# A change to a kernel

A Trainium2 kernel in raw Bass for eight cores. Each change is traced through the code before it is run; then its result is given, and at the end why.

## The inputs

From the reference program:

~~~python
kernel_name = 'mk_seq_postln_d1_jaxref_r8_d8bcbc'
_drawn_inputs = setup_inputs
def setup_inputs(seed: int=0):
    np.random.seed(seed)
    _w = jnp.asarray
    def _L0_attn_setup():
        import jax, jax.numpy as jnp
        import numpy as np
        NUM_HEADS = 16
        key = jax.random.key(seed)
        ks = jax.random.split(key, 5)
        B, S, D = (2, 256, 128)
        q = jax.random.normal(ks[0], (B, S, D), dtype=jnp.float32)
        k = jax.random.normal(ks[1], (B, S, D), dtype=jnp.float32)
        v = jax.random.normal(ks[2], (B, S, D), dtype=jnp.float32)
        in_w = jax.random.normal(ks[3], (3 * D, D), dtype=jnp.float32) * 0.02
        qkv_bias = jnp.zeros((3 * D,), dtype=jnp.float32)
        out_w = jax.random.normal(ks[4], (D, D), dtype=jnp.float32) * 0.02
        out_b = jnp.zeros((D,), dtype=jnp.float32)
        return {'q': q, 'k': k, 'v': v, 'in_w': in_w, 'qkv_bias': qkv_bias, 'out_w': out_w, 'out_b': out_b}
    _L0_attn_in = _L0_attn_setup()
    def _L0_ffn_setup():
        import jax, jax.numpy as jnp
        import numpy as np
        DIM = 128
        HIDDEN = 384
        SCALE = 1.0 / 127.0
        def _dequant(w_int, dtype):
            return w_int.astype(dtype) * jnp.asarray(SCALE, dtype)
        key = jax.random.key(seed)
        k_x, k_g, k_u, k_d = jax.random.split(key, 4)
        x = jax.random.normal(k_x, (4, 256, DIM), dtype=jnp.float32)
        w_gate = jax.random.randint(k_g, (HIDDEN, DIM), -127, 128, dtype=jnp.int32)
        w_up = jax.random.randint(k_u, (HIDDEN, DIM), -127, 128, dtype=jnp.int32)
        w_down = jax.random.randint(k_d, (DIM, HIDDEN), -127, 128, dtype=jnp.int32)
        return {'x': x, 'w_gate': w_gate, 'w_up': w_up, 'w_down': w_down}
    _L0_ffn_in = _L0_ffn_setup()
    _d = {'L0_attn_q': _L0_attn_in['q'], 'L0_attn_k': _L0_attn_in['k'], 'L0_attn_v': _L0_attn_in['v'], 'L0_attn_in_w': _L0_attn_in['in_w'], 'L0_attn_qkv_bias': _L0_attn_in['qkv_bias'], 'L0_attn_out_w': _L0_attn_in['out_w'], 'L0_attn_out_b': _L0_attn_in['out_b'], 'L0_ffn_w_gate': _L0_ffn_in['w_gate'], 'L0_ffn_w_up': _L0_ffn_in['w_up'], 'L0_ffn_w_down': _L0_ffn_in['w_down']}
    _x0 = _d['L0_attn_q']
    _d['L0_attn_q'] = jax.random.normal(jax.random.fold_in(jax.random.key(seed), 1), (8, 512, 128), dtype=_x0.dtype)
    del _x0
    return _d
def setup_inputs(seed=0):
    import zlib
    import numpy as np
    out = dict(_drawn_inputs(seed))
    spreads = {'L0_attn_qkv_bias': (0.0, 0.1), 'L0_attn_out_b': (0.0, 0.1)}
    factors = {'L0_attn_in_w': 8.0}
    for name, (base, spread) in spreads.items():
        noise = np.random.default_rng([zlib.crc32(name.encode()), seed]).standard_normal(out[name].shape)
        drawn = base * np.exp(spread * noise) if base else spread * noise
        out[name] = jnp.asarray(drawn.astype(out[name].dtype))
    for name, factor in factors.items():
        out[name] = (out[name] * factor).astype(out[name].dtype)
    return out
~~~

## The kernel

This version passes the check below.

~~~python
from contextlib import ExitStack
import numpy as np
import concourse.bass as bass
from concourse import mybir
from concourse.bass_utils import run_bass_kernel_spmd
ALU = mybir.AluOpType
ACT = mybir.ActivationFunctionType
AX = mybir.AxisListType
F32 = mybir.dt.float32
BF16 = mybir.dt.bfloat16
I32 = mybir.dt.int32
NCORES = 8
P = 128
S = 512
D = 128
H = 16
HD = D // H
HID = 384
C = HID // P
J = 4
G = H // J
HALVES = 2
HALF = S // HALVES
NT = HALF // P
KT = S // P
UNITS = HALVES * G
TILES = NT * J
PAIRS = H // 2
SLOTS = 8
SHIFT_SLOTS = 2
Q_PART, K_PART = (0, 0, 0, 1, 1, 2), (0, 1, 2, 0, 1, 0)
Q_SLOT, K_SLOT = (2, 5, 7), (2, 3, 4)
PARTS = 3
HEAD_ROWS = HD * SLOTS
SHIFT_ROWS = 2 * TILES
OROWS = 32
BANKS = 3
LEAD, GROWTH = 12, 4
DIRECT = 0, UNITS - 1
GATE_STEPS = ((UNITS - 2, 7), (UNITS - 1, 0), (UNITS - 1, 1))
TANH_STEPS = ((UNITS - 1, 1), (UNITS - 1, 2), (UNITS - 1, 4))
EPS = 1e-5
WEIGHT_SCALE = 1.0 / 127.0
SCORE_SCALE = 1.0 / float(HD) ** 0.5
TWO_ONES = float(np.uint32(0x3F803F80).view(np.float32))
WQ, WK, BIAS_Q, BIAS_K, ONES, FIRST = 0, P, 2 * P, 2 * P + 1, 2 * P + 2, 2 * P + 3
WV, WO, V_BIAS, IDENT, O_BIAS, LATER = 0, P, 2 * P, 3 * P, 4 * P, 4 * P + 1
def build_program():
    nc = bass.Bass("TRN2", target_bir_lowering=False)
    first_in = nc.dram_tensor("first_in", [P, FIRST], F32, kind="ExternalInput").ap()
    xT_in = nc.dram_tensor("xT_in", [P, S], F32, kind="ExternalInput").ap()
    later_in = nc.dram_tensor("later_in", [P, LATER], F32, kind="ExternalInput").ap()
    pick_in = nc.dram_tensor("pick_in", [P, 2, 2, PARTS, P], BF16, kind="ExternalInput").ap()
    ffn_in = nc.dram_tensor("ffn_in", [P, 3, HID], I32, kind="ExternalInput").ap()
    out = nc.dram_tensor("out", [S, D], F32, kind="ExternalOutput").ap()
    out_rows = out.rearrange("(h t p) d -> h p t d", h=HALVES, p=P)
    with ExitStack() as ctx:
        def sb(name, shape, dt=F32):
            return ctx.enter_context(nc.sbuf_tensor(name, shape, dt))
        def sem(name):
            return ctx.enter_context(nc.semaphore(name))
        first = sb("first", [P, FIRST])
        xT = sb("xT", [P, S])
        later = sb("later", [P, LATER])
        pick = sb("pick", [P, 2, 2, PARTS, P], BF16)
        w_int = sb("w_int", [P, 3, HID], I32)
        w_ffn = sb("w_ffn", [P, 3, HID])
        eps = sb("eps", [P, NT])
        minus_half = sb("minus_half", [P, NT])
        q_rest, k_rest = sb("q_rest", [P, S]), sb("k_rest", [P, S])
        q_parts, k_parts = sb("q_parts", [P, SLOTS, S], BF16), sb("k_parts", [P, SLOTS, S], BF16)
        q_stack = sb("q_stack", [P, HALVES, G, 2, HALF], BF16)
        k_stack = sb("k_stack", [P, PAIRS, S], BF16)
        warm = sb("warm", [P, S], BF16)
        primer = sb("primer", [P, 1])
        v_rows = sb("v_rows", [P, KT, P])
        v_ones = sb("v_ones", [P, G, KT, J, OROWS])
        neg_max = sb("neg_max", [P, 2, 2, TILES // 2])
        ident_bf = sb("ident_bf", [P, P], BF16)
        max_parts = sb("max_parts", [P, 2, 2, 2, TILES // 2], BF16)
        max_spread = sb("max_spread", [P, TILES // 2, P], BF16)
        shift_parts = sb("shift_parts", [SHIFT_ROWS, 2, P], BF16)
        probs = sb("probs", [P, 2, J, S])
        o_raw = sb("o_raw", [P, 2, HALF])
        recip = sb("recip", [P, 2, NT, J])
        o_rows = sb("o_rows", [P, HALVES, NT, P])
        oT = sb("oT", [P, HALVES, HALF])
        xT_biased = sb("xT_biased", [P, S])
        x1, result = (sb(name, [P, HALVES, NT, P]) for name in ("x1", "result"))
        norm1, norm2 = ([sb(f"{name}{k}", [P, HALVES, NT, *width]) for name, width in
                         (("stats", (6,)), ("mean_var", (2,)), ("var_eps", ()), ("rstd", ()))] for k in (1, 2))
        x1T = sb("x1T", [P, HALVES, HALF])
        tanh, gated = sb("tanh", [P, C, HALF]), sb("gated", [P, C, HALF])
        hidden = sb("hidden", [P, HALVES, C, HALF])
        ps_a = ctx.enter_context(nc.psum_tensor("ps_a", [P, BANKS, S], F32))
        ps_b = ctx.enter_context(nc.psum_tensor("ps_b", [P, BANKS, S], F32))
        ps_o = ctx.enter_context(nc.psum_tensor("ps_o", [P, S], F32))
        ps_m = ctx.enter_context(nc.psum_tensor("ps_m", [P, S], F32))
        first_loaded, xT_loaded, later_loaded = sem("first_loaded"), sem("xT_loaded"), sem("later_loaded")
        pick_loaded = sem("pick_loaded")
        ffn_loaded = sem("ffn_loaded")
        warm_set = sem("warm_set")
        slots_set, ones_set, const_set = sem("slots_set"), sem("ones_set"), sem("const_set")
        q_made, k_made, v_made = sem("q_made"), sem("k_made"), sem("v_made")
        q_first, k_first = sem("q_first"), sem("k_first")
        q_rested, k_rested = sem("q_rested"), sem("k_rested")
        q_second, k_second = sem("q_second"), sem("k_second")
        q_split, k_split = sem("q_split"), sem("k_split")
        q_late_split, q_late_repeated = sem("q_late_split"), sem("q_late_repeated")
        q_repeated, k_repeated = sem("q_repeated"), sem("k_repeated")
        q_picked, k_picked = sem("q_picked"), sem("k_picked")
        q_stacked, k_stacked = sem("q_stacked"), [sem(f"k_stacked{p}") for p in range(2)]
        q_filled = [[sem(f"q_filled{half}_{p}") for p in range(PAIRS)] for half in range(HALVES)]
        k_filled = [sem(f"k_filled{p}") for p in range(PAIRS)]
        shift_filled = [sem(f"shift_filled{u}") for u in range(UNITS)]
        v_kept, v_filled = sem("v_kept"), sem("v_filled")
        w_scaled, x_bias_added = sem("w_scaled"), sem("x_bias_added")
        a_scored, a_reduced = sem("a_scored"), sem("a_reduced")
        max_split, shift_turned, shift_kept = sem("max_split"), sem("shift_turned"), sem("shift_kept")
        ident_made, spread_set = sem("ident_made"), sem("spread_set")
        b_scored, exp_done, pv_done = sem("b_scored"), sem("exp_done"), sem("pv_done")
        o_kept, o_turned, recip_made, o_rows_made = sem("o_kept"), sem("o_turned"), sem("recip_made"), sem("o_rows_made")
        rows_turned, rows_kept, out_made = sem("rows_turned"), sem("rows_kept"), sem("out_made")
        stats1, stats2, mv1, mv2 = sem("stats1"), sem("stats2"), sem("mv1"), sem("mv2")
        var1, var2, rstd1, rstd2 = sem("var1"), sem("var2"), sem("rstd1"), sem("rstd2")
        x1_made, x1T_made, x1T_kept = sem("x1_made"), sem("x1T_made"), sem("x1T_kept")
        gate_made, up_made, tanh_done = sem("gate_made"), sem("up_made"), sem("tanh_done")
        gated_done, hidden_done, down_made = sem("gated_done"), sem("hidden_done"), sem("down_made")
        result_made, stored = sem("result_made"), sem("stored")
        ident = later[:, IDENT:IDENT + P]
        y1 = ((ps_a[:, 0, 0:P], ps_a[:, 1, 0:P]), (ps_m[:, 0:P], ps_o[:, 0:P]))
        y2 = ps_a[:, 0, 0:P], ps_a[:, 1, 0:P]
        up_banks = ps_o, ps_m, ps_a[:, 2, :]
        def place(u):
            return divmod(u, G)
        def head(g, j):
            return (J * g + j) // 2, j % 2
        def scored_by(m):
            return min(UNITS * TILES, LEAD + m + min(m, GROWTH))
        block = ctx.enter_context(nc.Block())
        @block.sync
        def _(sp):
            sp.dma_start(first[:, :], first_in).then_inc(first_loaded, 16)
            sp.dma_start(pick[:, :, :, :, :], pick_in).then_inc(pick_loaded, 16)
            sp.dma_start(later[:, :], later_in).then_inc(later_loaded, 16)
            sp.dma_start(w_int[:, :, :], ffn_in).then_inc(ffn_loaded, 16)
            def fill_q(half, p):
                sp.dma_start(q_stack[:, half, p // 2, p % 2, :],
                             q_parts[2 * HD * p:2 * HD * (p + 1), :, HALF * half:HALF * (half + 1)]
                             ).then_inc(q_filled[half][p], 16)
            def fill_k(p):
                sp.dma_start(k_stack[:, p, :], k_parts[2 * HD * p:2 * HD * (p + 1), :, :]).then_inc(k_filled[p], 16)
            def fill_shift(u):
                half, g = place(u)
                sp.wait_ge(shift_kept, u)
                for hh in range(2):
                    row = HEAD_ROWS * hh
                    sp.dma_start(q_stack[row:row + SHIFT_SLOTS, half, g, :, :].rearrange("c j s -> c (j s)"),
                                 shift_parts[TILES * hh:TILES * (hh + 1), u % 2, :]).then_inc(shift_filled[u], 16)
            sp.wait_ge(slots_set, 2)
            for p in range(2, PAIRS):
                if p == 2:
                    sp.wait_ge(k_repeated, 2)
                    sp.wait_ge(k_split, 2)
                fill_k(p)
                if p == 2:
                    sp.wait_ge(q_repeated, 2)
                    sp.wait_ge(q_split, 1)
                fill_q(0, p)
            fill_shift(1)
            sp.wait_ge(q_late_repeated, 2)
            sp.wait_ge(q_late_split, 1)
            for g in range(G):
                fill_q(1, 2 * g)
                fill_q(1, 2 * g + 1)
                fill_shift(g + 2)
            fill_shift(2 * G - 2)
            for half in range(HALVES):
                sp.wait_ge(result_made, half + 1)
                sp.dma_start(out_rows[half], result[:, half, :, :]).then_inc(stored, 16)
            sp.wait_ge(stored, 16 * HALVES)
        @block.tensor
        def _(pe):
            pe.wait_ge(warm_set, 1)
            def keep_warm_in(bank, count):
                for _ in range(count):
                    pe.matmul(bank, warm[:, 0:P], warm[:, :], start=True, stop=True)
            keep_warm_in(ps_a[:, 0, :], 8)
            pe.wait_ge(first_loaded, 16)
            pe.wait_ge(xT_loaded, 16)
            cols = [slice(HALF * n, HALF * (n + 1)) for n in range(2)]
            for n in range(2):
                pe.matmul(ps_b[:, n, 0:HALF], first[:, WK:WK + P], xT[:, cols[n]], start=True, stop=True
                          ).then_inc(k_made, 1)
            for n, bank in enumerate((ps_b[:, 2, :], ps_o)):
                pe.matmul(bank[:, 0:HALF], first[:, WQ:WQ + P], xT[:, cols[n]], start=True, stop=True
                          ).then_inc(q_made, 1)
            pe.wait_ge(pick_loaded, 16)
            for part, ready in enumerate((k_first, k_second, k_split)):
                pe.wait_ge(ready, 2)
                for p in range(2):
                    last = pe.matmul(ps_a[:, 2 * p, :], pick[:, 1, p, part, :], k_parts[:, K_SLOT[part], :],
                                     start=(part == 0), stop=(part == PARTS - 1))
            last.then_inc(k_picked, 1)
            for ready in (q_first, q_second, q_split):
                pe.wait_ge(ready, 1)
            for p in range(2):
                for part in range(PARTS):
                    last = pe.matmul(ps_a[:, 1, cols[p]], pick[:, 0, p, part, :],
                                     q_parts[:, Q_SLOT[part], cols[0]],
                                     start=(part == 0), stop=(part == PARTS - 1))
            last.then_inc(q_picked, 1)
            pe.wait_ge(later_loaded, 16)
            for t in range(KT):
                last = pe.matmul(ps_m[:, t * P:(t + 1) * P], xT[:, t * P:(t + 1) * P], later[:, WV:WV + P],
                                 start=True, stop=True)
            last.then_inc(v_made, 1)
            def score_a(n):
                u, a = divmod(n, TILES)
                (half, g), (t, j) = place(u), divmod(a, J)
                p, hh = head(g, j)
                rows = slice(HEAD_ROWS * hh, HEAD_ROWS * (hh + 1))
                if n < BANKS:
                    pe.wait_ge(k_stacked[p], 1)
                    pe.wait_ge(q_stacked, 1)
                elif u > 0 and t == 0 and j % 2 == 0:
                    pe.wait_ge(q_filled[half][p], 16)
                    if half == 0:
                        pe.wait_ge(k_filled[p], 16)
                if n >= BANKS:
                    pe.wait_ge(a_reduced, n - BANKS + 1)
                pe.matmul(ps_a[:, n % BANKS, :], q_stack[rows, half, g, j // 2, P * t:P * (t + 1)],
                          k_stack[rows, p, :], start=True, stop=True).then_inc(a_scored, 1)
            def score_b(m):
                u, b = divmod(m, TILES)
                (half, g), (kp, j) = place(u), divmod(b, J)
                p, hh = head(g, j)
                rows = slice(HEAD_ROWS * hh, HEAD_ROWS * (hh + 1))
                if b == 0:
                    pe.wait_ge(shift_filled[u], 2 if u in DIRECT else 32)
                if m >= BANKS:
                    pe.wait_ge(exp_done, m - BANKS + 1)
                else:
                    pe.wait_ge(*((k_rested, 1), (k_rested, 2), (q_rested, 1))[m])
                for i in range(2):
                    k0 = P * (2 * kp + i)
                    last = pe.matmul(ps_b[:, m % BANKS, HALF * i:HALF * (i + 1)], k_stack[rows, p, k0:k0 + P],
                                     q_stack[rows, half, g, j // 2, :], start=True, stop=True)
                last.then_inc(b_scored, 1)
            def weigh_values(u, kt):
                half, g = place(u)
                kp, i = divmod(kt, 2)
                if i == 0:
                    pe.wait_ge(exp_done, TILES * u + J * (kp + 1))
                if kt == 0:
                    pe.wait_ge(v_filled, g + 1)
                    if u == 0:
                        pe.wait_ge(q_rested, 2)
                    else:
                        pe.wait_ge(o_kept, u)
                for j in range(J):
                    last = pe.matmul(ps_o[OROWS * j:OROWS * (j + 1), 0:HALF], v_ones[:, g, kt, j, :],
                                     probs[:, kp, j, HALF * i:HALF * (i + 1)], start=(kt == 0), stop=(kt == KT - 1))
                if i == 1:
                    last.then_inc(pv_done, 1)
            def turn_shift(u, free):
                pe.wait_ge(max_split, 2 * u + 2)
                pe.wait_ge(*free)
                if u in DIRECT:
                    for n in range(TILES // 2):
                        last = pe.matmul(ps_m[:, P * n:P * (n + 1)], max_spread[:, n, :], ident_bf[:, :],
                                         start=True, stop=True)
                else:
                    last = pe.matmul(ps_m[0:SHIFT_ROWS, 0:P], max_parts[:, u % 2, :, :, :]
                                     .rearrange("p h c n -> p (h c n)"), ident_bf[:, :], start=True, stop=True)
                last.then_inc(shift_turned, 1)
            def turn_outputs(u, free):
                pe.wait_ge(o_kept, u + 1)
                pe.wait_ge(*free)
                for t in range(NT):
                    last = pe.transpose(ps_m[:, t * P:(t + 1) * P], o_raw[:, u % 2, t * P:(t + 1) * P], ident)
                last.then_inc(o_turned, 1)
            def turn_rows(half, bank, free):
                pe.wait_ge(o_rows_made, G * (half + 1))
                pe.wait_ge(*free)
                for t in range(NT):
                    last = pe.transpose(bank[:, t * P:(t + 1) * P], o_rows[:, half, t, :], ident)
                last.then_inc(rows_turned, 1)
            def residual_in(half, *free):
                pe.wait_ge(x_bias_added, 1)
                for banks_free in free:
                    pe.wait_ge(*banks_free)
                for t in range(NT):
                    at = HALF * half + P * t
                    pe.matmul(y1[half][t], xT_biased[:, at:at + P], ident, start=True, stop=False)
            def project_out(half):
                pe.wait_ge(rows_kept, half + 1)
                for t in range(NT):
                    last = pe.matmul(y1[half][t], oT[:, half, t * P:(t + 1) * P],
                                     later[:, WO:WO + P], start=False, stop=True)
                last.then_inc(out_made, 1)
            def turn_x1(half, bank, free):
                pe.wait_ge(x1_made, half + 1)
                pe.wait_ge(*free)
                for t in range(NT):
                    last = pe.transpose(bank[:, t * P:(t + 1) * P], x1[:, half, t, :], ident)
                last.then_inc(x1T_made, 1)
            def gate(half, c, to):
                pe.wait_ge(x1T_kept, half + 1)
                pe.wait_ge(w_scaled, 3)
                pe.matmul(to, w_ffn[:, 0, c * P:(c + 1) * P], x1T[:, half, :], start=True, stop=True
                          ).then_inc(gate_made, 1)
            def up(half, c, to):
                pe.matmul(to, w_ffn[:, 1, c * P:(c + 1) * P], x1T[:, half, :], start=True, stop=True
                          ).then_inc(up_made, 1)
            def x1_in(half, free):
                pe.wait_ge(*free)
                for t in range(NT):
                    pe.matmul(y2[t], x1T[:, half, t * P:(t + 1) * P], ident, start=True, stop=False)
            def down(half, c):
                pe.wait_ge(hidden_done, C * half + c + 1)
                for t in range(NT):
                    last = pe.matmul(y2[t], hidden[:, half, c, t * P:(t + 1) * P],
                                     w_ffn[:, 2, c * P:(c + 1) * P], start=False, stop=(c == C - 1))
                if c == C - 1:
                    last.then_inc(down_made, 1)
            for n in range(LEAD):
                score_a(n)
                if n == 0:
                    pe.wait_ge(q_rested, 1)
                if n < LEAD - 1:
                    keep_warm_in(ps_b[:, BANKS - 1, :], 1 if n else 2)
            pe.wait_ge(ident_made, 1)
            turn_shift(0, (v_kept, 1))
            for m in range(UNITS * TILES):
                u, s = divmod(m, TILES)
                score_b(m)
                for n in range(scored_by(m), scored_by(m + 1)):
                    score_a(n)
                if s == 2 and u >= 1:
                    for kt in (2, 3):
                        weigh_values(u - 1, kt)
                if s == 2 and u < UNITS - 1:
                    turn_shift(u + 1, (o_rows_made, u - 1) if u >= 2 else (shift_kept, 1) if u else (shift_filled[0], 2))
                if (u, s) == (G + 1, 3):
                    turn_rows(0, ps_m, (shift_kept, u + 1))
                if s == 6:
                    for kt in (0, 1):
                        weigh_values(u, kt)
                if s == 6 and u >= 1:
                    turn_outputs(u - 1, (rows_kept, 1) if u == G + 1 else (shift_kept, u + 1)
                                 if u < G + 1 else (shift_filled[UNITS - 1], 2) if u == G + 2 else (o_rows_made, u - 1))
                if (u, s) == (G + 1, 7):
                    residual_in(0, (a_reduced, UNITS * TILES))
                    project_out(0)
                if (u, s) == (G + 2, 5):
                    turn_x1(0, ps_a[:, 2, :], (a_reduced, UNITS * TILES))
                if (u, s) in GATE_STEPS:
                    c = GATE_STEPS.index((u, s))
                    gate(0, c, ps_a[:, c, 0:HALF])
                    up(0, c, ps_a[:, c, HALF:2 * HALF])
            pe.wait_ge(hidden_done, C)
            keep_warm_in(ps_a[:, 2, :], 2)
            for kt in (2, 3):
                weigh_values(UNITS - 1, kt)
            keep_warm_in(ps_a[:, 2, :], 3)
            turn_outputs(UNITS - 1, (o_rows_made, UNITS - 1))
            x1_in(0, (hidden_done, C))
            for c in range(C - 1):
                down(0, c)
            turn_rows(1, ps_a[:, 2, :], (hidden_done, C))
            residual_in(1, (o_rows_made, UNITS), (o_kept, UNITS))
            project_out(1)
            down(0, C - 1)
            pe.wait_ge(exp_done, UNITS * TILES)
            keep_warm_in(ps_b[:, 0, :], 13)
            turn_x1(1, ps_a[:, 2, :], (rows_kept, 2))
            keep_warm_in(ps_b[:, 0, :], 2)
            for c in range(C):
                gate(1, c, ps_b[:, c, 0:HALF])
            for c in range(C):
                up(1, c, up_banks[c][:, 0:HALF])
            x1_in(1, (result_made, 1))
            for c in range(C):
                down(1, c)
        @block.scalar
        def _(act):
            act.dma_start(xT[:, :], xT_in).then_inc(xT_loaded, 16)
            act.wait_ge(warm_set, 1)
            act.activation(primer[:, :], warm[:, 0:1], ACT.Exp)
            def first_part(made, n, dst, bank, bias, done):
                act.wait_ge(made, n + 1)
                act.activation(dst, bank[:, 0:HALF], ACT.Identity, bias=bias).then_inc(done, 1)
            def second_part(rested, n, dst, src, done):
                act.wait_ge(rested, n + 1)
                act.copy(dst, src).then_inc(done, 1)
            cols = [slice(HALF * n, HALF * (n + 1)) for n in range(2)]
            bias_q, bias_k = first[:, BIAS_Q:BIAS_Q + 1], first[:, BIAS_K:BIAS_K + 1]
            for n in range(2):
                first_part(k_made, n, k_parts[:, K_SLOT[0], cols[n]], ps_b[:, n, :], bias_k, k_first)
            first_part(q_made, 0, q_parts[:, Q_SLOT[0], cols[0]], ps_b[:, 2, :], bias_q, q_first)
            for n in range(2):
                second_part(k_rested, n, k_parts[:, K_SLOT[1], cols[n]], k_rest[:, cols[n]], k_second)
            second_part(q_rested, 0, q_parts[:, Q_SLOT[1], cols[0]], q_rest[:, cols[0]], q_second)
            first_part(q_made, 1, q_parts[:, Q_SLOT[0], cols[1]], ps_o, bias_q, q_first)
            act.wait_ge(k_picked, 1)
            act.activation(k_stack[:, 0, :], ps_a[:, 0, :], ACT.Identity, bias=first[:, ONES:ONES + 1]
                           ).then_inc(k_stacked[0], 1)
            act.wait_ge(q_picked, 1)
            act.copy(q_stack[:, 0, 0, :, :].rearrange("p j s -> p (j s)"), ps_a[:, 1, :]).then_inc(q_stacked, 1)
            act.wait_ge(v_made, 1)
            act.copy(v_rows[:, :, :].rearrange("p t n -> p (t n)"), ps_m[:, :]).then_inc(v_kept, 1)
            second_part(q_rested, 1, q_parts[:, Q_SLOT[1], cols[1]], q_rest[:, cols[1]], q_second)
            act.copy(q_parts[:, 3:5, cols[1]], q_parts[:, 2:3, cols[1]].to_broadcast([P, 2, HALF])
                     ).then_inc(q_late_repeated, 1)
            act.wait_ge(q_second, 2)
            act.copy(q_parts[:, 6, cols[1]], q_parts[:, 5, cols[1]]).then_inc(q_late_repeated, 1)
            act.wait_ge(ffn_loaded, 16)
            for w, scale in enumerate((WEIGHT_SCALE, WEIGHT_SCALE, 0.5 * WEIGHT_SCALE)):
                act.mul(w_ffn[:, w, :], w_int[:, w, :], scale).then_inc(w_scaled, 1)
            def exponential(m):
                u, b = divmod(m, TILES)
                kp, j = divmod(b, J)
                act.wait_ge(b_scored, m + 1)
                if u >= 1:
                    act.wait_ge(pv_done, 2 * (u - 1) + kp + 1)
                act.activation(probs[:, kp, j, :], ps_b[:, m % BANKS, :], ACT.Exp, scale=SCORE_SCALE
                               ).then_inc(exp_done, 1)
            def keep_shift_rows(u, hh):
                half, g = place(u)
                row = HEAD_ROWS * hh
                act.wait_ge(shift_turned, u + 1)
                act.copy(q_stack[row:row + SHIFT_SLOTS, half, g, :, :].rearrange("c j s -> c (j s)"),
                         ps_m[row:row + SHIFT_SLOTS, :]).then_inc(shift_filled[u], 1)
            def keep_outputs(u):
                act.wait_ge(pv_done, 2 * u + 2)
                if u >= 2:
                    act.wait_ge(o_turned, u - 1)
                act.copy(o_raw[:, u % 2, :], ps_o[:, 0:HALF]).then_inc(o_kept, 1)
            def keep_rows(half, bank):
                act.wait_ge(rows_turned, half + 1)
                act.copy(oT[:, half, :], bank[:, 0:HALF]).then_inc(rows_kept, 1)
            def keep_x1T(half, bank):
                act.wait_ge(x1T_made, half + 1)
                act.copy(x1T[:, half, :], bank[:, 0:HALF]).then_inc(x1T_kept, 1)
            def gate_tanh(half, c, bank):
                n = C * half + c
                act.wait_ge(*((gate_made, n + 1) if half else (up_made, n + 1)))
                if half:
                    act.wait_ge(gated_done, c + 1)
                act.activation(tanh[:, c, :], bank[:, 0:HALF], ACT.Tanh, scale=0.5).then_inc(tanh_done, 1)
            keep_shift_rows(0, 0)
            keep_shift_rows(0, 1)
            for m in range(UNITS * TILES):
                u, s = divmod(m, TILES)
                exponential(m)
                if (u, s) == (UNITS - 2, 3):
                    keep_shift_rows(UNITS - 1, 0)
                if s == 3 and u >= 1:
                    keep_outputs(u - 1)
                if (u, s) == (G + 1, 3):
                    keep_rows(0, ps_m)
                if (u, s) == (G + 2, 5):
                    keep_x1T(0, ps_a[:, 2, :])
                if (u, s) in TANH_STEPS:
                    c = TANH_STEPS.index((u, s))
                    gate_tanh(0, c, ps_a[:, c, :])
            def deviation(norm, mv_done, done):
                _, mean_var, std, _ = norm
                act.wait_ge(mv_done, 2)
                act.activation(std[:, 1, :], mean_var[:, 1, :, 1], ACT.Sqrt, bias=eps[:, 0:1]).then_inc(done, 1)
            keep_outputs(UNITS - 1)
            act.wait_ge(const_set, 2)
            act.activation(primer[:, :], eps[:, 0:1], ACT.Sqrt)
            keep_rows(1, ps_a[:, 2, :])
            deviation(norm1, mv1, var1)
            act.activation(primer[:, :], eps[:, 0:1], ACT.Tanh)
            keep_x1T(1, ps_a[:, 2, :])
            for c in range(C):
                gate_tanh(1, c, ps_b[:, c, :])
            act.activation(primer[:, :], eps[:, 0:1], ACT.Sqrt)
            deviation(norm2, mv2, var2)
        @block.vector
        def _(dve):
            dve.memset(warm[:, :].bitcast(F32), 0.0).then_inc(warm_set, 1)
            for parts, word in ((q_parts, 0.0), (k_parts, TWO_ONES)):
                dve.memset(parts[:, 0:SHIFT_SLOTS, :].rearrange("p c s -> p (c s)").bitcast(F32), word
                           ).then_inc(slots_set, 1)
            cols = [slice(HALF * n, HALF * (n + 1)) for n in range(2)]
            bias_q, bias_k = first[:, BIAS_Q:BIAS_Q + 1], first[:, BIAS_K:BIAS_K + 1]
            def rest(part_made, n, rest_of, bank, bias, parts, done):
                dve.wait_ge(part_made, n + 1)
                dve.scalar_tensor_tensor(out=rest_of[:, cols[n]], in0=bank[:, 0:HALF], scalar=bias,
                                         in1=parts[:, 2, cols[n]], op0=ALU.add, op1=ALU.subtract).then_inc(done, 1)
            def third_part(rested, second_made, n, rest_of, second, third, done):
                dve.wait_ge(rested, n + 1)
                dve.wait_ge(second_made, n + 1)
                dve.tensor_tensor(third[:, cols[n]], rest_of[:, cols[n]], second[:, cols[n]], ALU.subtract
                                  ).then_inc(done, 1)
            def repeat(parts, to, part, columns, done):
                dve.tensor_copy(parts[:, to, columns], parts[:, part:part + 1, columns]
                                .to_broadcast(parts[:, to, columns].shape)).then_inc(done, 1)
            for n in range(2):
                rest(k_first, n, k_rest, ps_b[:, n, :], bias_k, k_parts, k_rested)
            rest(q_first, 0, q_rest, ps_b[:, 2, :], bias_q, q_parts, q_rested)
            for n in range(2):
                third_part(k_rested, k_second, n, k_rest, k_parts[:, K_SLOT[1], :], k_parts[:, K_SLOT[2], :], k_split)
            third_part(q_rested, q_second, 0, q_rest, q_parts[:, Q_SLOT[1], :], q_parts[:, Q_SLOT[2], :], q_split)
            repeat(k_parts, slice(5, 8, 2), 2, slice(0, S), k_repeated)
            repeat(k_parts, slice(6, 7), 3, slice(0, S), k_repeated)
            dve.wait_ge(k_picked, 1)
            dve.tensor_scalar(k_stack[:, 1, :], ps_a[:, 2, :], first[:, ONES:ONES + 1], None, ALU.add
                              ).then_inc(k_stacked[1], 1)
            repeat(q_parts, slice(3, 5), 2, cols[0], q_repeated)
            repeat(q_parts, slice(6, 7), 5, cols[0], q_repeated)
            def maxima(n):
                u, a = divmod(n, TILES)
                t, j = divmod(a, J)
                dve.wait_ge(a_scored, n + 1)
                at = NT * (j // 2) + t
                dve.tensor_reduce(neg_max[:, u % 2, j % 2, at:at + 1], ps_a[:, n % BANKS, :], AX.X, ALU.max,
                                  negate=True).then_inc(a_reduced, 1)
            def keep_shift(u):
                dve.wait_ge(shift_turned, u + 1)
                if u >= 3:
                    dve.wait_ge(shift_filled[u - 2], 32)
                dve.tensor_copy(shift_parts[:, u % 2, :], ps_m[0:SHIFT_ROWS, 0:P]).then_inc(shift_kept, 1)
            def keep_shift_rows(u, hh):
                half, g = place(u)
                row = HEAD_ROWS * hh
                dve.wait_ge(shift_turned, u + 1)
                dve.tensor_copy(q_stack[row:row + SHIFT_SLOTS, half, g, :, :].rearrange("c j s -> c (j s)"),
                                ps_m[row:row + SHIFT_SLOTS, :]).then_inc(shift_filled[u], 1)
            def sums_inverse(u):
                dve.wait_ge(o_turned, u + 1)
                turned = ps_m[:, 0:HALF].rearrange("p (t j r) -> p t j r", t=NT, j=J)
                dve.reciprocal(recip[:, u % 2, :, :], turned[:, :, :, HD]).then_inc(recip_made, 1)
            def finish_heads(u):
                half, g = place(u)
                turned = ps_m[:, 0:HALF].rearrange("p (t j r) -> p t j r", t=NT, j=J)
                dve.wait_ge(recip_made, u + 1)
                dve.tensor_tensor(o_rows[:, half, :, J * HD * g:J * HD * (g + 1)]
                                  .rearrange("p t (j d) -> p t j d", j=J), turned[:, :, :, 0:HD],
                                  recip[:, u % 2, :, :].rearrange("p t (j o) -> p t j o", o=1)
                                  .to_broadcast([P, NT, J, HD]), ALU.mult).then_inc(o_rows_made, 1)
            def statistics(half, made, y, norm, stats_done, mv_done):
                stats, mean_var = norm[:2]
                dve.wait_ge(made, half + 1)
                for t in range(NT):
                    dve.bn_stats(stats[:, half, t, :], y[t]).then_inc(stats_done, 1)
                for t in range(NT):
                    dve.wait_ge(stats_done, NT * half + t + 1)
                    last = dve.bn_aggr(mean_var[:, half, t, :], stats[:, half, t, :])
                last.then_inc(mv_done, 1)
            def inverse(norm, var_ready, done):
                _, _, std, rstd = norm
                dve.wait_ge(var_ready, 2)
                dve.reciprocal(rstd[:, 1, :], std[:, 1, :]).then_inc(done, 1)
            def normalize(half, dst, y, norm, rstd_ready, done):
                _, mean_var, _, rstd = norm
                dve.wait_ge(rstd_ready, half + 1)
                for t in range(NT):
                    last = dve.tensor_scalar(dst[:, half, t, :], y[t], mean_var[:, half, t, 0:1],
                                             rstd[:, half, t:t + 1], ALU.subtract, ALU.mult)
                last.then_inc(done, 1)
            def gate_product(half, c, gates):
                dve.wait_ge(tanh_done, C * half + c + 1)
                dve.scalar_tensor_tensor(out=gated[:, c, :], in0=tanh[:, c, :], scalar=1.0,
                                         in1=gates, op0=ALU.add, op1=ALU.mult).then_inc(gated_done, 1)
            def hidden_product(half, c, ups):
                n = C * half + c
                dve.wait_ge(gated_done, n + 1)
                dve.wait_ge(up_made, n + 1)
                dve.tensor_tensor(hidden[:, half, c, :], gated[:, c, :], ups, ALU.mult).then_inc(hidden_done, 1)
            def statistics_1(half):
                statistics(half, out_made, y1[half], norm1, stats1, mv1)
            def statistics_2(half):
                statistics(half, down_made, y2, norm2, stats2, mv2)
            for n in range(LEAD):
                maxima(n)
                if n == 0:
                    rest(q_first, 1, q_rest, ps_o, bias_q, q_parts, q_rested)
            for m in range(UNITS * TILES):
                u, s = divmod(m, TILES)
                for n in range(scored_by(m), scored_by(m + 1)):
                    maxima(n)
                if s == 7 and u >= 1:
                    sums_inverse(u - 1)
                    finish_heads(u - 1)
                if s == 3 and u < UNITS - 2:
                    keep_shift(u + 1)
                if s == 3 and u == UNITS - 2:
                    keep_shift_rows(UNITS - 1, 1)
                if (u, s) == (G + 1, 7):
                    statistics_1(0)
                if (u, s) == (G + 2, 2):
                    normalize(0, x1, y1[0], norm1, rstd1, x1_made)
                if (u, s) in TANH_STEPS:
                    c = TANH_STEPS.index((u, s))
                    gate_product(0, c, ps_a[:, c, 0:HALF])
                    hidden_product(0, c, ps_a[:, c, HALF:2 * HALF])
            sums_inverse(UNITS - 1)
            finish_heads(UNITS - 1)
            statistics_1(1)
            statistics_2(0)
            inverse(norm1, var1, rstd1)
            normalize(1, x1, y1[1], norm1, rstd1, x1_made)
            normalize(0, result, y2, norm2, rstd2, result_made)
            for c in range(C):
                gate_product(1, c, ps_b[:, c, 0:HALF])
            for c in range(C):
                hidden_product(1, c, up_banks[c][:, 0:HALF])
            statistics_2(1)
            inverse(norm2, var2, rstd2)
            normalize(1, result, y2, norm2, rstd2, result_made)
        @block.gpsimd
        def _(pool):
            pool.memset(v_ones[:, :, :, :, :], 1.0).then_inc(ones_set, 1)
            pool.memset(minus_half[:, :], -0.5).then_inc(const_set, 1)
            pool.memset(eps[:, :], EPS).then_inc(const_set, 1)
            pool.memset(max_spread[:, :, :].rearrange("p n r -> p (n r)").bitcast(F32), 0.0).then_inc(spread_set, 1)
            pool.wait_ge(q_rested, 2)
            pool.wait_ge(q_second, 2)
            pool.tensor_tensor(q_parts[:, Q_SLOT[2], HALF:2 * HALF], q_rest[:, HALF:2 * HALF], q_parts[:, Q_SLOT[1], HALF:2 * HALF],
                               ALU.subtract).then_inc(q_late_split, 1)
            pool.wait_ge(later_loaded, 16)
            pool.tensor_copy(ident_bf[:, :], ident).then_inc(ident_made, 1)
            pool.wait_ge(v_kept, 1)
            pool.wait_ge(ones_set, 1)
            for g in range(G):
                cols = slice(J * HD * g, J * HD * (g + 1))
                bias = later[:, V_BIAS:V_BIAS + P][:, cols].rearrange("p (o j d) -> p o j d", o=1, j=J)
                pool.tensor_tensor(v_ones[:, g, :, :, 0:HD], v_rows[:, :, cols].rearrange("p t (j d) -> p t j d", j=J),
                                   bias.to_broadcast([P, KT, J, HD]), ALU.add).then_inc(v_filled, 1)
            pool.wait_ge(xT_loaded, 16)
            pool.tensor_scalar(xT_biased[:, :], xT[:, :], later[:, O_BIAS:O_BIAS + 1], 1.0, ALU.add, ALU.mult
                               ).then_inc(x_bias_added, 1)
            def split_maxima(u):
                if u in DIRECT:
                    spread = max_spread[:, :, :].rearrange("p n (h r) -> p h n r", h=2)
                    high, low = spread[:, :, :, 0], spread[:, :, :, 1]
                else:
                    high, low = max_parts[:, u % 2, :, 0, :], max_parts[:, u % 2, :, 1, :]
                pool.wait_ge(a_reduced, TILES * (u + 1))
                if u >= 2:
                    pool.wait_ge(shift_turned, u - 1)
                pool.tensor_copy(high, neg_max[:, u % 2, :, :]).then_inc(max_split, 1)
                pool.wait_ge(max_split, 2 * u + 1)
                pool.tensor_tensor(low, neg_max[:, u % 2, :, :], high, ALU.subtract).then_inc(max_split, 1)
            def inverse_deviation(half, norm, mv_done, var_ready, ready):
                _, mean_var, var_eps, rstd = norm
                pool.wait_ge(mv_done, half + 1)
                pool.tensor_tensor(var_eps[:, half, :], mean_var[:, half, :, 1], eps[:, :], ALU.add
                                   ).then_inc(var_ready, 1)
                pool.wait_ge(var_ready, half + 1)
                pool.tensor_tensor(rstd[:, half, :], var_eps[:, half, :], minus_half[:, :], ALU.pow
                                   ).then_inc(ready, 1)
            pool.wait_ge(const_set, 2)
            pool.wait_ge(spread_set, 1)
            for u in range(UNITS):
                split_maxima(u)
            inverse_deviation(0, norm1, mv1, var1, rstd1)
            inverse_deviation(0, norm2, mv2, var2, rstd2)
    return nc
def kernel(L0_attn_q, L0_attn_k, L0_attn_v, L0_attn_in_w, L0_attn_qkv_bias, L0_attn_out_w, L0_attn_out_b,
           L0_ffn_w_gate, L0_ffn_w_up, L0_ffn_w_down):
    x = np.asarray(L0_attn_q)
    in_w, qkv_bias = np.asarray(L0_attn_in_w), np.asarray(L0_attn_qkv_bias)
    ones = np.zeros((2, HD, SLOTS), np.float32)
    ones[:, :, 0:SHIFT_SLOTS] = 1.0
    pick = np.zeros((H, HD, 2, 2, PARTS, 2, HD, SLOTS), mybir.dt.np(BF16))
    for p in range(2):
        for hh in range(2):
            for d in range(HD):
                for slot in range(SLOTS - SHIFT_SLOTS):
                    for w, part in enumerate((Q_PART[slot], K_PART[slot])):
                        pick[2 * p + hh, d, w, p, part, hh, d, SHIFT_SLOTS + slot] = 1.0
    first = np.concatenate([in_w[0:D].T, in_w[D:2 * D].T, qkv_bias[0:D, None], qkv_bias[D:2 * D, None],
                            ones.reshape(P, 1)], axis=1)
    later = np.concatenate([
        in_w[2 * D:].T, np.asarray(L0_attn_out_w).T, np.broadcast_to(qkv_bias[2 * D:], (P, D)),
        np.eye(P, dtype=np.float32), np.asarray(L0_attn_out_b)[:, None]], axis=1)
    w_down = np.asarray(L0_ffn_w_down).T.reshape(C, P, D).transpose(1, 0, 2).reshape(P, HID)
    ffn = np.stack([np.asarray(L0_ffn_w_gate).T, np.asarray(L0_ffn_w_up).T, w_down], axis=1)
    shared = {"first_in": np.ascontiguousarray(first), "later_in": np.ascontiguousarray(later),
              "ffn_in": np.ascontiguousarray(ffn), "pick_in": pick.reshape(P, 2, 2, PARTS, P)}
    in_maps = [{**shared, "xT_in": np.ascontiguousarray(x[c].T)} for c in range(NCORES)]
    res = run_bass_kernel_spmd(build_program(), in_maps, core_ids=list(range(NCORES)))
    return np.stack([res.results[c]["out"] for c in range(NCORES)])
~~~

## The check

Each version is built for the chip and then run in the instruction-level simulator with its race detector on. The run must end, and the outputs must be finite and agree with the reference within bounds. A version can fail by a data race, a semaphore race, a deadlock, NaN or inf, wrong values, a read of memory that it has not written, or a refusal by the build. The simulator fills memory that was never written with NaN and refuses most reads of bytes that still belong to an earlier tile. The race detector takes semaphore waits and drains, with what follows from them, as order. Queue order serves between TensorE's matmuls and transposes, except in the row-tile case below; on another engine it does not order a compute instruction's write after an earlier compute instruction's read, whatever the distance. It also counts as data races, when nothing orders them, two engines on one PSUM bank and 32-partition quadrant, reads included; two matmuls from different row tiles of one tiling mode into one bank and quadrant; and two Pool instructions in which different Q7 cores both read or both write the same 16 partitions, the cores being counted from each operand's start partition. A wait on an engine's compute instruction covers its earlier compute instructions. Most reads of SBUF or PSUM bytes last written under another tensor's name are refused, padding included.

## Change 1, to the kernel above

~~~diff
--- before.py
+++ after.py
@@ -35,7 +35,7 @@
 SHIFT_ROWS = 2 * TILES
 OROWS = 32
 BANKS = 3
-LEAD, GROWTH = 12, 4
+LEAD, GROWTH = 12, 3
 DIRECT = 0, UNITS - 1
 GATE_STEPS = ((UNITS - 2, 7), (UNITS - 1, 0), (UNITS - 1, 1))
 TANH_STEPS = ((UNITS - 1, 1), (UNITS - 1, 2), (UNITS - 1, 4))
~~~

### Trace

1. The diff has one hunk: `LEAD, GROWTH = 12, 4` becomes `12, 3`. `GROWTH` is read only in `scored_by(m)`, which sets how far `score_a` (PE) and `maxima` (DVE) run ahead of `score_b(m)`. The places touched are the times at which `ps_a` banks, `a_scored`, `a_reduced` and `neg_max` are used. No shape or index changes.

2. Constants: `G` = 16/4 = 4, `UNITS` = 2*4 = 8, `TILES` = 2*4 = 8, so there are 64 tiles. Before the change, `scored_by(m)` = min(64, 16+m) for m >= 4. Now it is min(64, 15+m) for m >= 3. Values now: scored_by(0)=12, (1)=14, (2)=16, (3)=18, (4)=19, (5)=20. Each tile n from 12 to 63 still falls in exactly one range; scored_by(48)=63 and scored_by(49)=64. All 64 tiles are covered, and both engines use the same function, so no tile is skipped.

3. Does `turn_shift(u + 1, ...)` at s == 2 still find its maxima? It waits for `max_split` 2(u+1)+2. Pool reaches that after `pool.wait_ge(a_reduced, TILES * (u + 1))` taken for unit u+1, that is 8(u+2). At m = 8u+2 PE has issued tiles below scored_by(8u+3). For u=0 that is 18 against 16. For u=1, m=10, scored_by(11)=26 against 24. For u=6, m=50, the bound is 64 against 64. DVE at the same m has issued the same maxima before `keep_shift` at s == 3. These waits are met.

4. Could `neg_max[:, u % 2]` be overwritten early? Unit u+2 starts at tile 8(u+2). `turn_shift(u)` is issued at m = 8u-6, when PE has scored only to 8u+10 (for u=1, 18), and it waits for unit u's complete split. Tile 8u+16 comes later on the PE queue, and its maximum waits on `a_scored`. For u=0, `turn_shift(0)` stands before the loop with 12 tiles issued. The order is closed by `pe.wait_ge(max_split, 2 * u + 2)`.

5. The `ps_a` rotation depends on n alone: `pe.wait_ge(a_reduced, n - BANKS + 1)` guards each bank. Running one tile later does not alter it.

6. The remaining consumers of `a_reduced` have fixed positions in the loop. At `(u, s) == (G + 1, 7)`, that is u=5, s=7, m=47, PE runs `residual_in(0, (a_reduced, UNITS * TILES))`, which waits for `a_reduced` >= 64. How many tiles has PE issued by then? The loop `for n in range(scored_by(m), scored_by(m + 1))` at m=47 covers range(62, 63), only tile 62. With GROWTH 4 it covered range(63, 64), which issued tile 63 just before the wait.

7. Is there any other source for the 64th increment? `a_reduced` is incremented only in `maxima(n)`, once per tile. `maxima(63)` waits with `dve.wait_ge(a_scored, n + 1)`, that is 64. `a_scored` is incremented only by `score_a`, and `score_a(63)` now sits at m=48: range(scored_by(48), scored_by(49)) = range(63, 64). That is behind the wait of m=47 on the same in-order PE stream. So PE waits for `a_reduced` 64, DVE can reach at most 63, and the instruction that would free them stands behind PE's wait.

8. DVE at m=47 runs `maxima(62)`, then `sums_inverse(4)`, `finish_heads(4)` and `statistics_1(0)`, which waits for `out_made` 1 from `project_out(0)`. That matmul also stands behind the stuck PE wait. ACT goes on to `exponential(48)` and waits for `b_scored` 49, which never comes. Pool waits in `split_maxima(7)` for `a_reduced` 64. Every engine ends in a wait on the others.

9. Does something else fail before m=47? Up to there, tile operands, banks and semaphores are as before and guarded as in steps 3 to 5. The `GATE_STEPS` start at m=55 and `turn_x1(0)` at m=53, both after the stop. No wrong value can be compared, since `result` is never made.

10. The finding is a certain circular wait at m=47, independent of timing: PE needs `a_reduced` 64 while tile 63 is queued one step later. The data hazards around `ps_a` and `neg_max` close. The forecast is a deadlock.

Verdict before the run: it deadlocks (chance of passing: 2 in 100).

### Result

The version deadlocked.

~~~text
DeadlockException: Deadlock detected!
simulate(): machine quiescent with 5 timeline(s) still parked — deadlock:
  Core 0: DVE waits for PE, PE waits for DVE.
  Core 0: DVE is stuck at I-1296 (EventSemaphore, just before kernel.py:550): out_made (Sem181) is 0 and must be >= 1. PE I-619 (Matmult, kernel.py:299) would add 1, but comes 5 instructions after I-614, where PE is stuck; 1 more instruction would add to it.
  Core 0: PE is stuck at I-614 (EventSemaphore, just before kernel.py:295): a_reduced (Sem166) is 63 and must be >= 64. DVE I-1304 (TensorReduce, kernel.py:521) would add 1, but comes 8 instructions after I-1296, where DVE is stuck.
  Core 0: SP is stuck at I-95 (EventSemaphore, just before kernel.py:180): result_made (Sem199) is 0 and must be >= 1. DVE I-1358 (TensorScalarPtr, kernel.py:563) would add 1, but comes 62 instructions after I-1296, where DVE is stuck; 1 more instruction would add to it.
  Core 0: PL is stuck at I-1440 (EventSemaphore, just before kernel.py:647): a_reduced (Sem166) is 63 and must be >= 64. DVE I-1304 (TensorReduce, kernel.py:521) would add 1, but comes 8 instructions after I-1296, where DVE is stuck.
  Core 0: ACT is stuck at I-1018 (EventSemaphore, just before kernel.py:427): b_scored (Sem172) is 48 and must be >= 49. PE I-623 (Matmult, kernel.py:247) would add 1, but comes 9 instructions after I-614, where PE is stuck; 15 more instructions would add to it.
~~~

## Trying a fix

Steps 6 to 8 found this: PE's `a_reduced` wait (63 of 64) is `residual_in(0)`, and DVE's `out_made` wait (0 of 1) is `statistics_1(0)`. Bank 0 holds tile 63, so 64 is needed; both calls must follow tile 63, at m=48.

~~~diff
--- before.py
+++ after.py
@@ -351,5 +351,5 @@
                     turn_outputs(u - 1, (rows_kept, 1) if u == G + 1 else (shift_kept, u + 1)
                                  if u < G + 1 else (shift_filled[UNITS - 1], 2) if u == G + 2 else (o_rows_made, u - 1))
-                if (u, s) == (G + 1, 7):
+                if (u, s) == (G + 2, 0):
                     residual_in(0, (a_reduced, UNITS * TILES))
                     project_out(0)
@@ -592,5 +592,5 @@
                 if s == 3 and u == UNITS - 2:
                     keep_shift_rows(UNITS - 1, 1)
-                if (u, s) == (G + 1, 7):
+                if (u, s) == (G + 2, 0):
                     statistics_1(0)
                 if (u, s) == (G + 2, 2):
~~~

At m=48 PE issues `score_a(63)` before `residual_in(0)`, and DVE runs `maxima(63)` before `statistics_1(0)`, so both waits can be met. The count of 64 still guards bank 0. `normalize` at m=50, `turn_x1` at m=53 and the first gate at m=55 remain later. Pool needs only `a_reduced` 64 and earlier turns before it makes `rstd1`. The risk is an ordering that the old place gave by chance; none shows in the code. Chance of passing: 94 in 100.

The patched version passed the check.

The pass confirms that, with `GROWTH` 3 kept, the three moved calls end (`project_out(0)` moves with `residual_in(0)`) and no race or wrong value shows; the patched version was not run on a chip. The patch cures the fault and adds no wait. It gives up one loop step: the first half's residual and statistics start at m = 48. The forecast's "Pool needs only" is false: `inverse_deviation` also has `pool.wait_ge(mv_done, half + 1)`, which `statistics_1(0)` feeds.

## Why change 1 failed

The rule is that a wait for a full count must stand behind the instruction, on the same engine's stream, that leads to the last increment. It comes from the code's stream order and semaphore waits. In the first kernel `LEAD + GROWTH` = 16 put tile 63 at m = 47, just before the wait. A chip would most likely hang as well, since the Trainium skill's page on debugging hangs names an unsatisfiable set of semaphore waits as a cause (not run).

The trace in hindsight. The forecast was right, and for the right cause. Steps 6 and 7 decided it. Step 8's account of DVE, ACT and Pool matches the message; it leaves SP out, which waits for `result_made`. The result confirms that nothing stops the run before m = 47, as step 9 held. The closures in steps 3 to 5 rest on the code; the patched version keeps the same `scored_by`, ran past m = 47 to the end, and agrees with them.

To carry over. When a constant changes how far one loop runs ahead of another, compute the step at which its last item is issued, and compare that with every fixed step that waits for the full count on the same engine's queue. Do the same on the engine that makes the count: its last increment must not stand behind a wait that the first wait holds up, as `maxima(63)` stood behind `statistics_1(0)`.
